# A change to a kernel

A Trainium2 kernel in raw Bass. Each change is traced through the code before it is run; then its result is given, and at the end why.

## The inputs

From the reference program:

~~~python
kernel_name = 'mk_lm_tower_d1_tok_ids768_r4_5d402c'
~~~

The reference program's inputs, by name, type and shape:

~~~text
x: int32 [2, 1024]
mask_BS_f1_0: float32 [2, 1024]
L0_tok_W3: float32 [64, 5, 3]
L0_tok_W5: float32 [64, 5, 5]
L0_tok_W7: float32 [64, 5, 7]
L0_tok_ln_gamma: float32 [192]
L0_tok_ln_beta: float32 [192]
L0_attn_qkv_w: float32 [2304, 192]
L0_attn_qkv_b: float32 [2304]
L0_attn_proj_w: float32 [192, 768]
L0_attn_proj_b: float32 [192]
L0_ffn_gumbel_weights: float32 [3]
L0_ffn_n1l_g: float32 [192]
L0_ffn_n1l_b: float32 [192]
L0_ffn_n1s_g: float32 [192]
L0_ffn_n1s_b: float32 [192]
L0_ffn_w_qkv: float32 [192, 576]
L0_ffn_w_proj: float32 [192, 192]
L0_ffn_b_proj: float32 [192]
L0_ffn_n2l_g: float32 [192]
L0_ffn_n2l_b: float32 [192]
L0_ffn_n2s_g: float32 [192]
L0_ffn_n2s_b: float32 [192]
L0_ffn_w_fc1: float32 [192, 768]
L0_ffn_b_fc1: float32 [768]
L0_ffn_w_fc2: float32 [768, 192]
L0_ffn_b_fc2: float32 [192]
~~~

## The kernel

This version passes the check below. Parts that the changes do not touch are left out, as marked.

~~~python
from contextlib import ExitStack
import concourse.bass as bass
from concourse import mybir
F32 = mybir.dt.float32
F32R = mybir.dt.float32r
BF16 = mybir.dt.bfloat16
I32 = mybir.dt.int32
ALU = mybir.AluOpType
ACT = mybir.ActivationFunctionType
AX = mybir.AxisListType
P = 128
B = 2
S = 1024
N = B * S
C = 192
CH = C - P
TB = N // P
KB = S // P
HALF = S // 2
H = 12
D1 = 64
D2 = 16
PAIRS = H // 2
MROW = 96
KC = MROW + 2
CONV_ROWS = 99
# ... lines 27 to 30 left out
NROT = 3
NP = 4
def tower(nc, a, out):
    with ExitStack() as ctx:
        def sb(name, shape, dt=F32):
            return ctx.enter_context(nc.sbuf_tensor(name, shape, dt))
        def sem(name):
            return ctx.enter_context(nc.semaphore(name))
        PS = ctx.enter_context(nc.psum_tensor("PS", [P, 8, HALF], F32))
# ... lines 40 to 42 left out
        HT = sb("HT", [P, TB, C])
        XAh = sb("XAh", [P, N], F32R)
        XAl = sb("XAl", [P, N], F32R)
        XC = sb("XC", [P, N], F32R)
        BIG = sb("BIG", [P, 12288])
        QK = sb("QK", [P, 8 * S], F32R)
        PA = sb("PA", [P, 6 * S])
        TQ = sb("TQ", [P, S])
        HH = sb("HH", [P, S], F32R)
        LL = sb("LL", [P, S], F32R)
        V1 = sb("V1", [P, B, KB, P])
        WRAW = sb("WRAW", [P, 2, 3, P])
        WH = sb("WH", [P, 2, 3, P], F32R)
        WL = sb("WL", [P, 2, 3, P], F32R)
        WP1 = sb("WP1", [P, 2, PAIRS, C])
        WP2 = sb("WP2", [MROW, B, 2, C])
        MZ = sb("MZ", [P, 2, KB, P], BF16)
        MC = sb("MC", [P, 2, KB])
        DEN = sb("DEN", [P, HALF])
        REC = sb("REC", [P, HALF])
        ORAW = sb("ORAW", [P, HALF])
# ... lines 64 to 73 stand in the diff
        qks = sb("qks", [P, 1])
        bvc = sb("bvc", [P, PAIRS])
        maskc = sb("maskc", [P, TB])
# ... lines 77 to 79 left out
        rows = sb("rows", [P, 5, C])
        bias1 = sb("bias1", [P, C])
        bias2 = sb("bias2", [P, B, C])
        biasM = sb("biasM", [P, B, C])
# ... lines 84 to 87 left out
        def q2_of(u):
            return QK[:, (4 + u % 2) * S:(5 + u % 2) * S]
        def k2_of(u):
            return QK[:, (6 + u % 2) * S:(7 + u % 2) * S]
# ... lines 92 to 95 left out
        def prob(i):
            return PA[:, (i % NP) * S:(i % NP + 1) * S]
        def psum_of(u):
            return PA[:, (NP + u % 2) * S:(NP + 1 + u % 2) * S]
        OT = BIG[:, :].rearrange("p (b h x n) -> p b h x n", b=B, h=PAIRS, x=2)
        Y = BIG[:, 0:TB * C].rearrange("p (t c) -> p t c", t=TB)
        NT = BIG[:, TB * C:TB * C + TB * 2 * P].rearrange("p (t c) -> p t c", t=TB)
        V2W = D2 + 1
        V2 = BIG[:, 6144:6144 + B * KB * H * V2W].rearrange("p (b t h d) -> p b t h d", b=B, t=KB, h=H)
        O2S = [BIG[:, 9600 + 256 * i:9856 + 256 * i] for i in range(2)]
        HB = BIG[:, 3072:3072 + 3 * FB * HALF].rearrange("p (e m n) -> p e m n", e=3, m=FB)
        V2S = V1[:, 0, :, :].rearrange("p a b -> p (a b)")[:, 0:3 * KB * V2W].rearrange("p (u t d) -> p u t d", u=3, t=KB)
        O2U = [x[0:MROW, :].bitcast(F32).rearrange("p (g n) -> p g n", g=2) for x in (XAh, XAl)]
        R2 = [x.rearrange("p (b n) -> p b n", b=B) for x in (XC[0:MROW, :].bitcast(F32), BIG[0:MROW, 7168:9216])]
        O2 = BIG[0:MROW, 3072:3072 + 4 * S].rearrange("p (g b n) -> p g b n", g=2, b=B)
# ... lines 111 to 113 left out
        W2R = BIG[:, 9408:9408 + 6 * C]
        W2h = QK[:, 6 * S:6 * S + 6 * C]
        W2l = [QK[:, 6 * S + 6 * C:6 * S + 9 * C], WL[:, :, :, :].rearrange("p a b c -> p (a b c)")[:, 0:3 * C]]
# ... lines 117 to 123 stand in the diff
        RD = nc.dram_tensor("RD", [2, B, H // 2, S], F32, kind="Internal").ap()
        phase_done = sem("phase_done")
        loads = sem("loads")
        dve_step = sem("dve_step")
        act_step = sem("act_step")
        pool_step = sem("pool_step")
        consts = sem("consts")
# ... lines 131 to 136 stand in the diff
        xt_high = sem("xt_high")
        xt_t = sem("xt_t")
        xt_low = sem("xt_low")
# ... lines 140 to 144 left out
        rowmax = sem("rowmax")
# ... lines 146 to 148 left out
        rot_done = sem("rot_done")
        pv_done = sem("pv_done")
        psum_step = sem("psum_step")
        o_copied = sem("o_copied")
        rec_done = sem("rec_done")
        ot_done = sem("ot_done")
# ... lines 155 to 158 left out
        proj_ready = sem("proj_ready")
        proj_used = sem("proj_used")
# ... lines 161 to 179 left out
        def barrier(eng, name):
            nphase[name] = nphase.get(name, 0) + 1
# ... lines 182 to 187 stand in the diff
        def unit_tiles(j, var):
            t = []
# ... lines 190 to 207 left out
        START = [PRO, PRO + BODY0 - BODY, PRO + BODY0 + (PAIRS - 2) * BODY]
        tile_no = [{key_of(t): START[var] + n for n, t in enumerate(t for j in range(4) for t in unit_tiles(j, var))}
                   for var in (FIRST, MID, LAST)]
        R1 = START[LAST] + len(tile_no[LAST])
# ... lines 212 to 219 left out
        VBLK = [range(0, 3), range(3, 6), range(6, 8)]
# ... lines 221 to 224 left out
        def _(sp):
            for dst, src in [(PA[0:CONV_ROWS, 0:N].bitcast(I32), a["windows"]), (PA[0:CONV_ROWS, N:N + C], a["convw"]),
                             (vocab[:, :], a["vocab"]), (maskc[:, :], a["mask"]), (identF[:, :], a["ident"]),
                             (gcols[:, :, :, :, :].rearrange("p a b c d -> p (a b c d)"), a["gcols"]),
                             (qks[:, :], a["qks"]), (bvc[:, :], a["bvc"]), (b1c[:, :], a["b1c"]),
                             (WP1[:, :, :, :].rearrange("p a b c -> p (a b c)"), a["wp1"]),
                             (WP2[:, 0, :, :].rearrange("p b c -> p (b c)"), a["wp2"]),
# ... lines 232 to 239 stand in the diff
                sp.wait_ge(ll_done, nth)
                mb, mc = moved_b[k % 2], moved_c[k % 2]
                for dst, src, sem_ in [(q_of(k)[0:D1], HH[0:D1], mb), (q_of(k)[D1:P], LL[0:D1], mb),
                                       (k_of(k)[0:D1], HH[D1:P], mb), (k_of(k)[D1:P], HH[D1:P], mb),
                                       (q2_of(k)[0:D1], HH[0:D1], mc), (k2_of(k)[0:D1], LL[D1:P], mc)]:
                    sp.dma_start(dst.bitcast(F32), src.bitcast(F32)).then_inc(sem_, 16)
# ... lines 246 to 260 left out
                    move(j, nth)
            body1(0, FIRST)
# ... lines 263 to 272 stand in the diff
                for part in range(2):
                    sp.dma_start(k3_of(k)[2 * D2 * part:2 * D2 * part + 2 * D2].bitcast(F32),
                                 KD[b, h, D2 * part:D2 * part + D2].unsqueeze(0).broadcast_to([2, D2, S]))\
                        .then_inc(loaded3[k % 3], 16)
            for n, (m, b) in enumerate(M2):
                sp.wait_ge(q2_high, 2 * n + 2)
                sp.wait_ge(q2_low, 2 * n + 2)
                dst = (QD if m < 2 else KD)[b, 6 * (m % 2):6 * (m % 2) + 6]
                sp.dma_start(dst[:, 0:D2, :], HS[n % 2][0:MROW].bitcast(F32)).then_inc(q2_stored[n % 2], 16)
# ... lines 282 to 333 left out
            for i in range(2):
                sp.wait_ge(o2_stored[i], 64 * (H + 1))
            gather(1, 3, 6)
            sums(1)
            sp.dma_start(PA[:, 4 * FB * C:4 * FB * C + 2 * F], a["wfc1"]).then_inc(w_loaded, 16)
            sp.wait_ge(w_loaded, 32)
# ... lines 340 to 347 stand in the diff
            sp.wait_ge(stored, 16 * TB)
            barrier(sp, "sp")
        @block.gpsimd
        def _(pool):
            nc.gpsimd.memset(ones[:, :], 1.0).then_inc(consts, 1)
            nc.gpsimd.memset(MZ[:, :, :, :], 0.0).then_inc(consts, 1)
            pool.wait_ge(loads, 16 * 13)
            nc.gpsimd.tensor_scalar(WP2[:, 1, :, :], WP2[:, 0, :, :], gw[0:MROW, 0:1], None, ALU.mult).then_inc(pool_step, 1)
            nc.gpsimd.tensor_scalar(bias2[:, 1, :], rows[:, 3, :], gw[:, 0:1], None, ALU.mult).then_inc(pool_step, 1)
# ... lines 357 to 364 stand in the diff
                    u = 4 * p + j
                    for i in range(1, KB):
                        pool.wait_ge(rot_done, number(var, p, (j, "C", 1, i)) + 1)
                        if i == 1:
                            pool.wait_ge(rec_done, 4 * u + 4)
                            nc.gpsimd.tensor_tensor(psum_of(j), prob(0), prob(1), ALU.add).then_inc(psum_step, 1)
                        else:
                            pool.wait_ge(psum_step, NP + 7 * u + i - 1)
                            nc.gpsimd.tensor_tensor(psum_of(j), prob(i), psum_of(j), ALU.add).then_inc(psum_step, 1)
            body1(0, FIRST)
# ... lines 375 to 392 stand in the diff
                stage_v(u % 2, u // 2, u)
            def body2(it, last):
# ... lines 395 to 400 left out
            body2(H // 3 - 1, True)
            pool.wait_ge(w_loaded, 48)
            w = PA[:, 0:FB * C]
# ... lines 404 to 411 stand in the diff
            act.wait_ge(loads, 16 * 13)
            for t in range(TB):
# ... lines 414 to 439 stand in the diff
            def t_half(k, hh, hcol, n):
                take(n)
                nc.scalar.activation(TQ[:, HALF * hh:HALF * hh + HALF], rotT[k % NROT], ACT.Identity,
                                     scale=qks[:, 0:1], bias=qkbs[:, hcol:hcol + 1]).then_inc(rot_done, 1)
            def v_tile(k, b, part, n):
                take(n)
                blk = VBLK[part]
                nc.scalar.activation(V1[:, b, blk[0]:blk[-1] + 1, :].rearrange("p t d -> p (t d)"),
                                     rotT[k % NROT][:, 0:P * len(blk)], ACT.Copy).then_inc(rot_done, 1)
# ... lines 449 to 489 left out
            def copy_o(u):
                act.wait_ge(pv_done, NP + KB * (u + 1))
                act.wait_ge(ot_done, 2 * u + 2)
                nc.scalar.activation(ORAW[:, :], psO, ACT.Copy).then_inc(o_copied, 1)
            body1(0, FIRST)
            with act.Fori(1, PAIRS - 1) as p:
# ... lines 496 to 507 stand in the diff
                    if hh == 0 and n >= 2:
                        act.wait_ge(q2_stored[n % 2], 32 * (n // 2))
                    nc.scalar.activation(HS[n % 2][0:MROW, HALF * hh:HALF * hh + HALF], PS[0:MROW, (2 * n + hh) % 4, :],
                                         ACT.Identity, scale=0.25 if m < 2 else 1.0).then_inc(q2_high, 1)
# ... lines 512 to 521 left out
            def body2(it, last):
                for j in range(6):
                    u = 6 * it + j
                    k = ROT2 * j + PRO2
                    for i in range(KB):
                        if i == 7:
                            if not (last and j == 5):
                                for hh in range(2):
                                    act.wait_ge(rot_ready, base + it * 6 * ROT2 + k + 1)
                                    nc.scalar.activation(q3_of(j + 1)[MROW:MROW + 2, HALF * hh:HALF * hh + HALF],
                                                         rotT[k % NROT][MROW:MROW + 2, :], ACT.Copy).then_inc(rot_done, 1)
                                    k += 1
                        for hh in range(2):
                            act.wait_ge(rot_ready, base + it * 6 * ROT2 + k + 1)
                            if hh == 0:
                                act.wait_ge(pv_done, PV1 - NP + KB * u + i + 1)
                            nc.scalar.activation(prob(i)[:, HALF * hh:HALF * hh + HALF], rotT[k % NROT], ACT.Exp)\
                                .then_inc(rot_done, 1)
                            k += 1
# ... lines 541 to 550 stand in the diff
                    for m in range(FB):
                        act.wait_ge(fc1_ready, nh + 1)
# ... lines 553 to 559 left out
        def _(dve):
            cnt = [0]
            def link(ins):
                cnt[0] += 1
                ins.then_inc(dve_step, 1)
                dve.wait_ge(dve_step, cnt[0])
# ... lines 566 to 593 stand in the diff
            nc.vector.tensor_scalar(E, PA[0:CONV_ROWS, 0:N].bitcast(I32), vocab[0:CONV_ROWS, 0:1], None, ALU.is_equal)\
                .then_inc(conv_in, 1)
            link(nc.vector.tensor_copy(identB[:, :], identF[:, :]))
            dve.wait_ge(pool_step, 5)
            for i, heads, ch in ((1, HKEEP[1] * D2, KEEP[1]), (2, HKEEP[2] * D2, KEEP[2])):
                w = WP2[0:heads, 1, 0, 0:ch]
                note(nc.vector.scalar_tensor_tensor(out=w, in0=WP2[0:heads, 0, 0, 0:ch], scalar=gw[0:heads, i:i + 1], in1=w,
                                                    op0=ALU.mult, op1=ALU.add))
                for bias, r in ((bias2, 3), (biasM, 4)):
# ... lines 603 to 645 stand in the diff
                nc.vector.tensor_copy(WH[:, :, :, :], WRAW[:, :, :, :]).then_inc(wh_done, 1)
                dve.wait_ge(wh_done, 2 * p + 2)
                nc.vector.tensor_tensor(WL[:, :, :, :], WRAW[:, :, :, :], WH[:, :, :, :].bitcast(F32), ALU.subtract)\
                    .then_inc(wl_done, 1)
            def parts(u, n):
                dve.wait_ge(rot_done, n + 1)
                nc.vector.tensor_copy(HH[:, :], TQ[:, :]).then_inc(hh_done, 1)
# ... lines 653 to 723 left out
                body1(p, MID)
            body1(PAIRS - 1, LAST)
# ... lines 726 to 752 stand in the diff
                    if hh == 0 and n >= 2:
                        dve.wait_ge(q2_stored[n % 2], 32 * (n // 2))
                    s = slice(HALF * hh, HALF * hh + HALF)
                    nc.vector.scalar_tensor_tensor(out=LS[n % 2][0:MROW, s], in0=PS[0:MROW, (2 * n + hh) % 4, :],
                                                   scalar=0.25 if m < 2 else 1.0, in1=HS[n % 2][0:MROW, s].bitcast(F32),
                                                   op0=ALU.mult, op1=ALU.subtract).then_inc(q2_low, 1)
# ... lines 759 to 804 left out
            Zh, Zl = QK[0:MROW, 4 * F:5 * F], QK[0:MROW, 5 * F:6 * F]
            link(nc.vector.tensor_copy(Mh, raw))
# ... lines 807 to 831 stand in the diff
            barrier(dve, "dve")
        @block.tensor
# ... lines 834 to 858 stand in the diff
            def a_tile(k, b, hd, hh):
                for c, (x, w, r) in enumerate(CHUNKS):
                    mm = pe.matmul(rotT[k % NROT], w[:, r, hd, :], x[:, S * b + HALF * hh:S * b + HALF * hh + HALF],
                                   start=(c == 0), stop=(c == len(CHUNKS) - 1))
                mm.then_inc(rot_ready, 1)
            def v_tile(k, b, part):
                for x_, t in enumerate(VBLK[part]):
                    for c, (x, w, r) in enumerate(CHUNKS):
                        mm = pe.matmul(rotT[k % NROT][:, P * x_:P * x_ + P], x[:, S * b + P * t:S * b + P * t + P],
                                       w[:, r, 2, :], start=(c == 0), stop=(c == len(CHUNKS) - 1))
                mm.then_inc(rot_ready, 1)
            def m_tile(k, j, hh):
                for i in range(4):
                    mm = pe.matmul(rotT[k % NROT][:, P * i:P * i + P], MZ[:, j % 2, 4 * hh + i, :], identB[:, :],
                                   start=True, stop=True)
                mm.then_inc(rot_ready, 1)
            def b_tile(q, k_, i, n):
                pe.wait_ge(rowmax, n - 1)
                for hh in range(2):
                    mm = pe.matmul(scoreB[i % 2][:, hh, :], q[:, P * i:P * i + P], k_[:, HALF * hh:HALF * hh + HALF],
# ... lines 879 to 884 stand in the diff
                a_tile(n, 0, n // 2, n % 2)
            for part in range(3):
# ... lines 887 to 889 left out
            for i in range(KB):
                if i < 2:
                    for hh in range(2):
                        mm = pe.matmul(scoreB[i % 2][:, hh, :], q_of(0)[:, P * i:P * i + P],
# ... lines 894 to 903 left out
            def pv(j, i, u):
# ... lines 905 to 907 left out
                for lo in range(2):
                    half = lo if odd == 0 else 1 - lo
                    mm = pe.matmul(psO[D1 * lo:D1 * lo + D1, :], V1[:, b, i, D1 * odd:D1 * odd + D1],
# ... lines 911 to 964 left out
            def pv_wait(j, i, p, var):
                pe.wait_ge(rot_done, number(var, p, (j, "C", 1, i)) + 1)
# ... lines 967 to 970 left out
            pv_wait(3, KB - 1, PAIRS - 1, LAST)
            pv(3, KB - 1, 4 * PAIRS - 1)
# ... lines 973 to 994 stand in the diff
                m, b = M2[n // 2]
                if n >= 4:
                    pe.wait_ge(q2_low, n - 3)
                for c, (x, w, o) in enumerate(CH2):
                    mm = pe.matmul(PS[0:MROW, n % 4, :], w[:, o + MROW * m:o + MROW * m + MROW],
                                   x[:, S * b + HALF * (n % 2):S * b + HALF * (n % 2) + HALF], start=(c == 0), stop=(c == 4))
                mm.then_inc(q2_ready, 1)
            for t in range(TB):
                if t >= 4:
                    pe.wait_ge(q2_high, 16 + t - 3)
                for c, (x, w, o) in enumerate(CH2):
                    mm = pe.matmul(PS[:, 4 + t % 4, 0:C], x[:, P * t:P * t + P], w[:, o + 2 * C:o + 3 * C],
# ... lines 1007 to 1013 stand in the diff
                    pe.wait_ge(loaded3[n // KB], LOADS3)
                b_tile(q3_of(n // KB), k3_of(n // KB), n % KB, KB * UB + n)
            pe.wait_ge(mz_ready, UB + 2)
            pe.wait_ge(q2_high, 16 + TB)
            for hh in range(2):
                m_tile(hh, 0, hh)
            pe.wait_ge(rot_done, R1 + PRO2)
            def pv2(j, i, u):
# ... lines 1022 to 1024 left out
                for g in range(4):
                    mm = pe.matmul(psO[32 * g:32 * g + V2W, 0:256], V2S[:, j % 3, i, :], prob(i)[:, 256 * g:256 * g + 256],
                                   start=(i == 0), stop=(i == KB - 1))
                mm.then_inc(pv_done, 1)
            def body2(it, last):
                base = R1 + it * 6 * ROT2
                for j in range(6):
                    u = 6 * it + j
                    k = ROT2 * j + PRO2
                    for i in range(KB):
# ... lines 1035 to 1046 left out
                        for hh in range(2):
                            pe.wait_ge(rot_done, base + k - NROT + 1)
                            mm = pe.matmul(rotT[k % NROT], k3_of(j)[0:KC, P * i:P * i + P],
# ... lines 1050 to 1060 left out
                pe.wait_ge(rot_done, base + kk[1] + 1)
# ... lines 1062 to 1065 left out
            body2(H // 3 - 1, True)
            pe.wait_ge(rowmax, KB * 2 * UB)
            pe.wait_ge(o2_copied, 2 * H + 1)
# ... lines 1069 to 1087 stand in the diff
            HALFW = [(XAh[0:MROW], Mh[0:MROW], 0), (XAl[0:MROW], Mh[0:MROW], 0), (XAh[0:MROW], Ml[0:MROW], 0)]
            THIRD = [(XAh[0:MROW], Zh, 0), (XAl[0:MROW], Zh, 0), (XAh[0:MROW], Zl, 0)]
            pe.wait_ge(pool_step, 5 + 3)
            nh = 0
            for g in range(4):
                evals = [0] if g < 2 else [0, 1, 2]
                for e in evals:
                    chunks = (FULL, HALFW, THIRD)[e]
                    for m in range(FB):
                        if nh >= 4:
                            pe.wait_ge(fc1_used, nh - 3)
                        for c, (x, w, o) in enumerate(chunks):
                            mm = pe.matmul(PS[:, nh % 4, :], w[:, o + P * m:o + P * m + P], x[:, HALF * g:HALF * g + HALF],
# ... lines 1101 to 1129 left out
    for at in (0, 64):
# ... lines 1131 to 1148 left out
    for s_, n_ in ((1, "n1"), (2, "n2")):
# ... lines 1150 to 1185 left out
~~~

## The check

Each version is built for the chip and then run in the instruction-level simulator with its race detector on. The run must end, and the outputs must be finite and agree with the reference within bounds. A version can fail by a data race, a semaphore race, a deadlock, NaN or inf, wrong values, a read of memory that it has not written, or a refusal by the build. The simulator fills memory that was never written with NaN and refuses most reads of bytes that still belong to an earlier tile.

## Change 1, to the kernel above

~~~diff
--- before.py
+++ after.py
@@ -64,10 +64,11 @@
         identF = sb("identF", [P, P])
         identB = sb("identB", [P, P], BF16)
         ones = sb("ones", [P, D1])
-        STAT = sb("STAT", [P, TB, 6])
-        MV = sb("MV", [P, TB, 2])
-        SD = sb("SD", [P, TB])
-        RS = sb("RS", [P, TB])
+        STAT = sb("STAT", [P, 5, TB, 6])
+        MV = sb("MV", [P, 5, TB, 2])
+        SD = sb("SD", [P, 5, TB])
+        RS = sb("RS", [P, 5, TB])
+        NB = sb("NB", [P, 5, TB])
         gcols = sb("gcols", [P, 3, B, 2, 2])
         qkb = sb("qkb", [P, 2])
         qkbs = sb("qkbs", [P, 2])
@@ -117,7 +118,11 @@
         HS = [HH[:, :], PA[:, 4 * S:5 * S].bitcast(F32R)]
         LS = [LL[:, :], PA[:, 5 * S:6 * S].bitcast(F32R)]
         M2 = [(m, b) for m in (0, 2, 1, 3) for b in range(B)]
-        XS = V1[:, :, :, :].rearrange("p b t d -> p (b t d)")
+        def xs(stage, g, c):
+            at = PA[:, 4 * S:6 * S] if stage == 0 else V1[:, :, :, :].rearrange("p b t d -> p (b t d)")
+            return at[:, (2 * (g % 2) + c) * HALF:(2 * (g % 2) + c + 1) * HALF]
+        def xbank(stage, g, c):
+            return PS[:, (4 if stage else 0) + 2 * (g % 2) + c, :]
         QD = nc.dram_tensor("QD", [B, H, 2 * D2, S], F32, kind="Internal").ap()
         KD = nc.dram_tensor("KD", [B, H, 2 * D2, S], F32, kind="Internal").ap()
         OD = nc.dram_tensor("OD", [B, H, V2W, S], F32, kind="Internal").ap()
@@ -131,6 +136,12 @@
         conv_in = sem("conv_in")
         conv_out = sem("conv_out")
         h0_ready = sem("h0_ready")
+        bias_ready = sem("bias_ready")
+        rs_ready = sem("rs_ready")
+        norm_done = sem("norm_done")
+        affine_done = sem("affine_done")
+        twice_done = sem("twice_done")
+        ht_ready = sem("ht_ready")
         var_ready = sem("var_ready")
         std_ready = sem("std_ready")
         tr_done = sem("tr_done")
@@ -182,6 +193,13 @@
             eng.drain().then_inc(phase_done, 1)
             eng.wait_ge(phase_done, 5 * nphase[name])
         block = ctx.enter_context(nc.Block())
+        LN = [(HT, HT, 1e-12), (HT, NT, 1e-5), (HT, Y, 1e-5), (Y, NT, 1e-5), (Y, NT, 1e-5)]
+        DOUBLE = [(0, 0), (0, 1), (1, 0), (0, 2), (1, 1), (0, 3), (1, 2), (1, 3)]
+        ITEMS = [[(j, g) for j, g in DOUBLE], [(2 + j, g) for j, g in DOUBLE], [(4, g) for g in range(4)]]
+        ITEM0 = [0, 8, 16]
+        TAKE = [{4: [0], 6: [1], 7: [2, 3]}, {4: [0], 6: [1], 7: [2, 3]}, {1: [0], 2: [1], 3: [2, 3]}]
+        def normed(stage, j, g):
+            return 4 * (ITEM0[stage] + ITEMS[stage].index((j, g)) + 1)
         BSLOT = [0, 0, 1, 2, 2, 2, 1, 0]
         PRO = 9
         FIRST, MID, LAST = range(3)
@@ -232,8 +250,6 @@
                              (gw[:, :], a["gw"].partition_broadcast(P)),
                              (rows[:, :, :], a["rows"].partition_broadcast(P))]:
                 sp.dma_start(dst, src).then_inc(loads, 16)
-            barrier(sp, "sp")
-            barrier(sp, "sp")
             sp.dma_start(WRAW[:, :, :, :].rearrange("p a b c -> p (a b c)"), a["w1"][0]).then_inc(raw1, 16)
             sp.dma_start(qkb[:, :], a["qkb"][0]).then_inc(raw1, 16)
             def move(k, nth):
@@ -263,10 +279,8 @@
             with sp.Fori(1, PAIRS - 1) as p:
                 body1(p, MID)
             body1(PAIRS - 1, LAST)
-            barrier(sp, "sp")
-            barrier(sp, "sp")
+            sp.wait_ge(norm_done, normed(1, 3, 3))
             sp.dma_start(W2R, a["w2qkv"]).then_inc(w_loaded, 16)
-            barrier(sp, "sp")
             def load3(b, h, k):
                 sp.dma_start(q3_of(k)[0:4 * D2].bitcast(F32), QD[b, h].unsqueeze(0).broadcast_to([2, 2 * D2, S]))\
                     .then_inc(loaded3[k % 3], 16)
@@ -340,8 +354,6 @@
             reciprocals_out(1)
             reciprocals_in(1)
             sp.dma_start(PA[:, 0:FB * C], a["wfc2"]).then_inc(w_loaded, 16)
-            barrier(sp, "sp")
-            barrier(sp, "sp")
             for t in range(TB):
                 sp.wait_ge(fc2_used, t + 1)
                 sp.dma_start(out[P * t:P * t + P, :], HT[:, t, :]).then_inc(stored, 16)
@@ -357,8 +369,34 @@
             nc.gpsimd.tensor_scalar(biasM[:, 1, :], rows[:, 4, :], gw[:, 0:1], None, ALU.mult).then_inc(pool_step, 1)
             nc.gpsimd.tensor_copy(bias2[:, 0, :], rows[:, 3, :]).then_inc(pool_step, 1)
             nc.gpsimd.tensor_copy(biasM[:, 0, :], rows[:, 4, :]).then_inc(pool_step, 1)
-            barrier(pool, "pool")
-            barrier(pool, "pool")
+            pool.wait_ge(pool_step, 5)
+            for i in range(2):
+                nc.gpsimd.memset(q2_of(i)[D1:P].bitcast(F32), 0.0).then_inc(consts, 1)
+                nc.gpsimd.memset(k2_of(i)[D1:P].bitcast(F32), 0.0).then_inc(consts, 1)
+            pool.wait_ge(consts, 6)
+            for i in range(2):
+                nc.gpsimd.memset(k2_of(i)[MROW:MROW + 2].bitcast(F32), 1.0).then_inc(consts, 1)
+            pool.wait_ge(consts, 8)
+            naff = [0]
+            def affine(g):
+                pool.wait_ge(norm_done, normed(0, 0, g))
+                blocks = HT[:, 4 * g:4 * g + 4, :]
+                for r, op in ((0, ALU.mult), (1, ALU.add)):
+                    naff[0] += 1
+                    nc.gpsimd.tensor_tensor(blocks, blocks, rows[:, r, :].unsqueeze(1).broadcast_to([P, 4, C]), op)\
+                        .then_inc(affine_done, 1)
+                    pool.wait_ge(affine_done, naff[0])
+            def twice(stage, j, g):
+                pool.wait_ge(norm_done, normed(stage, j, g))
+                nc.gpsimd.tensor_copy(NT[:, 4 * g:4 * g + 4, C:2 * P], NT[:, 4 * g:4 * g + 4, P:C]).then_inc(twice_done, 1)
+            for j, g in ITEMS[0]:
+                if j == 0:
+                    affine(g)
+                else:
+                    twice(0, 1, g)
+            pool.wait_ge(bias_ready, 1)
+            nc.gpsimd.tensor_tensor(HT[:, :, :], HT[:, :, :], bias1[:, :].unsqueeze(1).broadcast_to([P, TB, C]), ALU.add)\
+                .then_inc(ht_ready, 1)
             pool.sem_inc(psum_step, NP)
             def body1(p, var):
                 for j in range(4):
@@ -375,18 +413,24 @@
             with pool.Fori(1, PAIRS - 1) as p:
                 body1(p, MID)
             body1(PAIRS - 1, LAST)
-            barrier(pool, "pool")
+            pool.wait_ge(norm_done, normed(1, 2, 0))
+            pool.wait_ge(psum_step, NP + 7 * 2 * H)
             for i in range(3):
                 nc.gpsimd.memset(q3_of(i)[D1:P].bitcast(F32), 0.0).then_inc(consts, 1)
                 nc.gpsimd.memset(k3_of(i)[D1:P].bitcast(F32), 0.0).then_inc(consts, 1)
-            pool.wait_ge(consts, 4 + 6)
+            pool.wait_ge(consts, 8 + 6)
             for i in range(3):
                 nc.gpsimd.memset(k3_of(i)[MROW:MROW + 2].bitcast(F32), 1.0).then_inc(consts, 1)
-            barrier(pool, "pool")
-            barrier(pool, "pool")
+            pool.wait_ge(consts, 8 + 9)
+            for g in range(4):
+                twice(1, 3, g)
+            pool.wait_ge(tr_done, 8)
             nc.gpsimd.memset(V2[:, :, :, :, D2:V2W], 1.0).then_inc(consts, 1)
             pool.wait_ge(q2_high, 16 + TB)
-            pool.wait_ge(consts, 4 + 9 + 1)
+            pool.wait_ge(consts, 8 + 9 + 1)
+            for b in range(B):
+                nc.gpsimd.tensor_tensor(HT[:, KB * b:KB * b + KB, :], HT[:, KB * b:KB * b + KB, :],
+                                        biasM[:, b, :].unsqueeze(1).broadcast_to([P, KB, C]), ALU.add).then_inc(ht_ready, 1)
             def stage_v(b, h, k):
                 nc.gpsimd.tensor_copy(V2S[:, k % 3, :, :], V2[:, b, :, h, :]).then_inc(v2s_ready, 1)
             for u in range(3):
@@ -404,8 +448,10 @@
             for i in range(3):
                 nc.gpsimd.tensor_scalar(PA[:, (i + 1) * FB * C:(i + 2) * FB * C], w, gw[:, i:i + 1], None, ALU.mult)\
                     .then_inc(pool_step, 1)
-            barrier(pool, "pool")
-            barrier(pool, "pool")
+            for g in range(4):
+                twice(2, 4, g)
+            pool.wait_ge(ht_ready, 3)
+            nc.gpsimd.tensor_tensor(HT[:, :, :], HT[:, :, :], Y[:, :, :], ALU.add).then_inc(ht_ready, 1)
             barrier(pool, "pool")
         @block.scalar
         def _(act):
@@ -414,26 +460,35 @@
                 act.wait_ge(conv_out, t // 2 * 2 + 2)
                 nc.scalar.activation(HT[:, t, :], PS[:, t // 2, 256 * (t % 2):256 * (t % 2) + C], ACT.Identity,
                                      scale=maskc[:, t:t + 1]).then_inc(h0_ready, 1)
-            nstd = [0]
-            def std():
-                nstd[0] += 1
-                act.wait_ge(var_ready, nstd[0])
-                nc.scalar.activation(SD[:, :], SD[:, :], ACT.Sqrt).then_inc(std_ready, 1)
-            std()
-            std()
-            barrier(act, "act")
             nx = [0]
-            def transposed(stage):
-                for g in range(4):
-                    nx[0] += 1
-                    act.wait_ge(tr_done, nx[0])
-                    cols = slice(HALF * g, HALF * g + HALF)
-                    for c, dst in ((0, XAh), (1, XC)):
-                        nc.scalar.activation(dst[:, cols], PS[:, 2 * (g % 2) + c, :], ACT.Identity,
-                                             scale=gcols[:, stage, g // 2, c, 0:1], bias=gcols[:, stage, g // 2, c, 1:2])\
-                            .then_inc(xt_high, 1)
-            transposed(0)
-            barrier(act, "act")
+            def x_parts(stage, g):
+                nx[0] += 1
+                act.wait_ge(tr_done, nx[0])
+                if g >= 2:
+                    act.wait_ge(xt_low, 2 * (nx[0] - 2))
+                cols = slice(HALF * g, HALF * g + HALF)
+                for c, dst in ((0, XAh), (1, XC)):
+                    for to, s_ in ((xs(stage, g, c), xt_t), (dst[:, cols], xt_high)):
+                        nc.scalar.activation(to, xbank(stage, g, c), ACT.Identity, scale=gcols[:, stage, g // 2, c, 0:1],
+                                             bias=gcols[:, stage, g // 2, c, 1:2]).then_inc(s_, 1)
+            def layer_norms(stage):
+                def deviation(k):
+                    j, g = ITEMS[stage][k]
+                    act.wait_ge(var_ready, ITEM0[stage] + k + 1)
+                    sd = SD[:, j, 4 * g:4 * g + 4]
+                    nc.scalar.activation(sd, sd, ACT.Sqrt).then_inc(std_ready, 1)
+                deviation(0)
+                for k, (j, g) in enumerate(ITEMS[stage]):
+                    if k + 1 < len(ITEMS[stage]):
+                        deviation(k + 1)
+                    act.wait_ge(rs_ready, ITEM0[stage] + k + 1)
+                    src, dst, _ = LN[j]
+                    for t in range(4 * g, 4 * g + 4):
+                        nc.scalar.activation(dst[:, t, 0:C], src[:, t, :], ACT.Identity, scale=RS[:, j, t:t + 1],
+                                             bias=NB[:, j, t:t + 1]).then_inc(norm_done, 1)
+                    for g_ in TAKE[stage].get(k, []):
+                        x_parts(stage, g_)
+            layer_norms(0)
             act.sem_inc(o_copied, 1)
             def take(n):
                 act.wait_ge(rot_ready, n + 1)
@@ -496,12 +551,7 @@
                 body1(p, MID)
             body1(PAIRS - 1, LAST)
             copy_o(4 * PAIRS - 1)
-            barrier(act, "act")
-            std()
-            std()
-            barrier(act, "act")
-            transposed(1)
-            barrier(act, "act")
+            layer_norms(1)
             for n, (m, b) in enumerate(M2):
                 for hh in range(2):
                     act.wait_ge(q2_ready, 2 * n + hh + 1)
@@ -541,10 +591,7 @@
             with act.Fori(0, H // 3 - 1) as it:
                 body2(it, False)
             body2(H // 3 - 1, True)
-            std()
-            barrier(act, "act")
-            transposed(2)
-            barrier(act, "act")
+            layer_norms(2)
             nh = 0
             for g in range(4):
                 for e in range(1 if g < 2 else 3):
@@ -566,28 +613,45 @@
             def note(ins):
                 cnt[0] += 1
                 ins.then_inc(dve_step, 1)
-            nln = [0]
-            def stats(src, eps):
-                for t in range(TB):
-                    note(nc.vector.bn_stats(STAT[:, t, :], src[:, t, :]))
-                dve.wait_ge(dve_step, cnt[0])
-                for t in range(TB):
-                    note(nc.vector.bn_aggr(MV[:, t, :], STAT[:, t, :]))
-                dve.wait_ge(dve_step, cnt[0])
-                nln[0] += 1
-                nc.vector.tensor_scalar(SD[:, :], MV[:, :, 1], eps, None, ALU.add).then_inc(var_ready, 1)
-                dve.wait_ge(std_ready, nln[0])
-                link(nc.vector.reciprocal(RS[:, :], SD[:, :]))
-            def twice():
-                link(nc.vector.tensor_copy(NT[:, :, C:2 * P], NT[:, :, P:C]))
-            def normalise(dst, src):
-                for t in range(TB):
-                    note(nc.vector.tensor_scalar(dst[:, t, 0:C], src[:, t, :], MV[:, t, 0:1], RS[:, t:t + 1],
-                                                 ALU.subtract, ALU.mult))
-                dve.wait_ge(dve_step, cnt[0])
+            nx = [0]
+            def x_low(stage, g):
+                nx[0] += 1
+                n = nx[0]
+                cols = slice(HALF * g, HALF * g + HALF)
+                dve.wait_ge(xt_high, 2 * n - 1)
+                nc.vector.tensor_tensor(XAl[:, cols], xs(stage, g, 0), XAh[:, cols].bitcast(F32), ALU.subtract)\
+                    .then_inc(xt_low, 1)
+                dve.wait_ge(xt_high, 2 * n)
+                nc.vector.tensor_tensor(XC[64:P, cols], xs(stage, g, 1)[64:P], XC[64:P, cols].bitcast(F32), ALU.subtract)\
+                    .then_inc(xt_low, 1)
+            def layer_norms(stage, before):
+                def stats(k):
+                    j, g = ITEMS[stage][k]
+                    before(j, g)
+                    src, _, eps = LN[j]
+                    blocks = range(4 * g, 4 * g + 4)
+                    for t in blocks:
+                        note(nc.vector.bn_stats(STAT[:, j, t, :], src[:, t, :]))
+                    dve.wait_ge(dve_step, cnt[0])
+                    for t in blocks:
+                        note(nc.vector.bn_aggr(MV[:, j, t, :], STAT[:, j, t, :]))
+                    dve.wait_ge(dve_step, cnt[0])
+                    nc.vector.tensor_scalar(SD[:, j, 4 * g:4 * g + 4], MV[:, j, 4 * g:4 * g + 4, 1], eps, None, ALU.add)\
+                        .then_inc(var_ready, 1)
+                stats(0)
+                for k, (j, g) in enumerate(ITEMS[stage]):
+                    if k + 1 < len(ITEMS[stage]):
+                        stats(k + 1)
+                    cols = slice(4 * g, 4 * g + 4)
+                    dve.wait_ge(std_ready, ITEM0[stage] + k + 1)
+                    link(nc.vector.reciprocal(RS[:, j, cols], SD[:, j, cols]))
+                    nc.vector.scalar_tensor_tensor(out=NB[:, j, cols], in0=MV[:, j, cols, 0], scalar=-1.0, in1=RS[:, j, cols],
+                                                   op0=ALU.mult, op1=ALU.mult).then_inc(rs_ready, 1)
+                    for g_ in TAKE[stage].get(k, []):
+                        x_low(stage, g_)
             dve.wait_ge(loads, 16 * 13)
             E = QK[0:CONV_ROWS, 0:N]
-            WS = WH[:, :, :, :].rearrange("p a b c -> p (a b c)")[0:CONV_ROWS, 0:C]
+            WS = HH[0:CONV_ROWS, 0:C]
             link(nc.vector.tensor_copy(WS, PA[0:CONV_ROWS, N:N + C]))
             link(nc.vector.tensor_tensor(WS[64:CONV_ROWS], PA[64:CONV_ROWS, N:N + C], WS[64:CONV_ROWS].bitcast(F32),
                                          ALU.subtract))
@@ -603,43 +667,14 @@
                     note(nc.vector.scalar_tensor_tensor(out=bias[:, 1, 0:ch], in0=rows[:, r, 0:ch], scalar=gw[:, i:i + 1],
                                                         in1=bias[:, 1, 0:ch], op0=ALU.mult, op1=ALU.add))
                 dve.wait_ge(dve_step, cnt[0])
-            dve.wait_ge(h0_ready, TB)
-            stats(HT, 1e-12)
-            normalise(HT, HT)
-            g3 = rows[:, 0, :].unsqueeze(1).broadcast_to([P, TB, C])
-            b3 = rows[:, 1, :].unsqueeze(1).broadcast_to([P, TB, C])
-            link(nc.vector.tensor_tensor(HT[:, :, :], HT[:, :, :], g3, ALU.mult))
-            link(nc.vector.tensor_tensor(HT[:, :, :], HT[:, :, :], b3, ALU.add))
-            stats(HT, 1e-5)
-            normalise(NT, HT)
-            twice()
-            barrier(dve, "dve")
-            nx = [0]
-            def transposed(stage):
-                for g in range(4):
-                    nx[0] += 1
-                    n = nx[0]
-                    cols = slice(HALF * g, HALF * g + HALF)
-                    t = [XS[:, (2 * (g % 2) + c) * HALF:(2 * (g % 2) + c + 1) * HALF] for c in range(2)]
-                    if g >= 2:
-                        dve.wait_ge(xt_low, 2 * (n - 2))
-                    for c in range(2):
-                        dve.wait_ge(xt_high, 2 * (n - 1) + c + 1)
-                        nc.vector.tensor_scalar(t[c], PS[:, 2 * (g % 2) + c, :], gcols[:, stage, g // 2, c, 0:1],
-                                                gcols[:, stage, g // 2, c, 1:2], ALU.mult, ALU.add).then_inc(xt_t, 1)
-                    dve.wait_ge(xt_t, 2 * n)
-                    nc.vector.tensor_tensor(XAl[:, cols], t[0], XAh[:, cols].bitcast(F32), ALU.subtract).then_inc(xt_low, 1)
-                    nc.vector.tensor_tensor(XC[64:P, cols], t[1][64:P], XC[64:P, cols].bitcast(F32), ALU.subtract)\
-                        .then_inc(xt_low, 1)
-                dve.wait_ge(xt_low, 2 * nx[0])
-            transposed(0)
-            for i in range(2):
-                note(nc.vector.memset(q2_of(i)[D1:P].bitcast(F32), 0.0))
-                note(nc.vector.memset(k2_of(i)[D1:P].bitcast(F32), 0.0))
-            dve.wait_ge(dve_step, cnt[0])
-            for i in range(2):
-                nc.vector.memset(k2_of(i)[MROW:MROW + 2].bitcast(F32), 1.0).then_inc(consts, 1)
-            barrier(dve, "dve")
+            dve.wait_ge(proj_ready, 1)
+            nc.vector.tensor_tensor(bias1[:, :], PS[:, 7, 0:C], rows[:, 2, :], ALU.add).then_inc(bias_ready, 1)
+            def before0(j, g):
+                if j == 0:
+                    dve.wait_ge(h0_ready, 4 * g + 4)
+                else:
+                    dve.wait_ge(affine_done, 2 * g + 2)
+            layer_norms(0, before0)
             def split_w(p):
                 dve.wait_ge(raw1, 32 * p + 32)
                 nc.vector.tensor_scalar(qkbs[:, :], qkb[:, :], qks[:, 0:1], None, ALU.mult).then_inc(wh_done, 1)
@@ -726,27 +761,25 @@
             for q in range(4):
                 recip(4 * PAIRS - 1, q, number(LAST, PAIRS - 1, (3, "D", 0, 0)))
             outputs(4 * PAIRS - 1, 3, PAIRS - 1)
-            barrier(dve, "dve")
-            dve.wait_ge(proj_ready, 1)
-            link(nc.vector.tensor_tensor(bias1[:, :], PS[:, 7, 0:C], rows[:, 2, :], ALU.add))
-            for t in range(TB):
-                link(nc.vector.tensor_tensor(HT[:, t, :], HT[:, t, :], bias1[:, :], ALU.add))
-                dve.wait_ge(proj_ready, t + 2)
-                nc.vector.tensor_tensor(HT[:, t, :], PS[:, t % 7, 0:C], HT[:, t, :], ALU.add).then_inc(proj_used, 1)
-            dve.wait_ge(proj_used, TB)
-            stats(HT, 1e-5)
-            normalise(Y, HT)
-            stats(Y, 1e-5)
-            normalise(NT, Y)
-            twice()
-            barrier(dve, "dve")
+            def before1(j, g):
+                if j == 2:
+                    for t in range(4 * g, 4 * g + 4):
+                        dve.wait_ge(proj_ready, t + 2)
+                        note_used(nc.vector.tensor_tensor(HT[:, t, :], PS[:, t % 4, 0:C], HT[:, t, :], ALU.add))
+                    dve.wait_ge(proj_used, used[0])
+                else:
+                    dve.wait_ge(norm_done, normed(1, 2, g))
+            used = [0]
+            def note_used(ins):
+                used[0] += 1
+                ins.then_inc(proj_used, 1)
+            dve.wait_ge(ht_ready, 1)
+            layer_norms(1, before1)
             dve.wait_ge(w_loaded, 16)
             link(nc.vector.tensor_copy(W2h, W2R))
             for i in range(2):
                 s = slice(3 * C * i, 3 * C * i + 3 * C)
                 nc.vector.tensor_tensor(W2l[i], W2R[:, s], W2h[:, s].bitcast(F32), ALU.subtract).then_inc(wl_done, 1)
-            transposed(1)
-            barrier(dve, "dve")
             for n, (m, b) in enumerate(M2):
                 for hh in range(2):
                     dve.wait_ge(q2_high, 2 * n + hh + 1)
@@ -807,25 +840,17 @@
             link(nc.vector.tensor_tensor(Ml, raw, Mh.bitcast(F32), ALU.subtract))
             scale_outputs(1)
             dve.wait_ge(dve_step, cnt[0])
-            for t in range(TB):
-                dve.wait_ge(proj_ready, TB + 1 + t + 1)
-                nc.vector.tensor_tensor(Y[:, t, :], PS[:, t % 8, 0:C], Y[:, t, :], ALU.add).then_inc(proj_used, 1)
             note(nc.vector.memset(Zh[64:MROW].bitcast(F32), 0.0))
             note(nc.vector.memset(Zl[64:MROW].bitcast(F32), 0.0))
             note(nc.vector.tensor_copy(Zh[0:64], Mh[0:64, 0:F].bitcast(F32)))
             note(nc.vector.tensor_copy(Zl[0:64], Ml[0:64, 0:F].bitcast(F32)))
-            dve.wait_ge(proj_used, 2 * TB)
-            stats(Y, 1e-5)
-            normalise(NT, Y)
-            twice()
-            link(nc.vector.tensor_tensor(HT[:, :, :], HT[:, :, :], Y[:, :, :], ALU.add))
-            for b in range(B):
-                note(nc.vector.tensor_tensor(HT[:, KB * b:KB * b + KB, :], HT[:, KB * b:KB * b + KB, :],
-                                             biasM[:, b, :].unsqueeze(1).broadcast_to([P, KB, C]), ALU.add))
-            dve.wait_ge(dve_step, cnt[0])
-            barrier(dve, "dve")
-            transposed(2)
-            barrier(dve, "dve")
+            def before2(j, g):
+                for t in range(4 * g, 4 * g + 4):
+                    dve.wait_ge(proj_ready, TB + 1 + t + 1)
+                    note_used(nc.vector.tensor_tensor(Y[:, t, :], PS[:, t % 4, 0:C], Y[:, t, :], ALU.add))
+                dve.wait_ge(proj_used, used[0])
+            layer_norms(2, before2)
+            dve.wait_ge(ht_ready, 4)
             for t in range(TB):
                 dve.wait_ge(fc2_ready, t + 1)
                 nc.vector.tensor_tensor(HT[:, t, :], PS[:, 4 + t % 4, 0:C], HT[:, t, :], ALU.add).then_inc(fc2_used, 1)
@@ -834,25 +859,29 @@
         def _(pe):
             pe.wait_ge(conv_in, 1)
             pe.wait_ge(dve_step, 2)
-            WS = WH[:, :, :, :].rearrange("p a b c -> p (a b c)")[0:CONV_ROWS, 0:C]
+            WS = HH[0:CONV_ROWS, 0:C]
             for t in range(TB):
                 pe.matmul(PS[:, t // 2, 256 * (t % 2):256 * (t % 2) + C], QK[0:CONV_ROWS, P * t:P * t + P], WS,
                           start=True, stop=True).then_inc(conv_out, 1)
-            barrier(pe, "pe")
+            pe.wait_ge(h0_ready, TB)
+            for p in range(PAIRS):
+                mm = pe.matmul(PS[:, 7, 0:C], bvc[:, p:p + 1].broadcast_to([P, P]), WP1[:, 0, p, :],
+                               start=(p == 0), stop=(p == PAIRS - 1))
+            mm.then_inc(proj_ready, 1)
             nx = [0]
-            def transposed():
-                n0 = nx[0]
-                for g in range(4):
-                    if g >= 2:
-                        pe.wait_ge(xt_t, 2 * (n0 + g - 1))
-                    for tb in range(4):
-                        pe.transpose(PS[:, 2 * (g % 2), P * tb:P * tb + P], NT[:, 4 * g + tb, 0:P], identF[:, :])
-                        c2 = NT[:, 4 * g + tb, P:2 * P]
-                        mm = pe.transpose(PS[:, 2 * (g % 2) + 1, P * tb:P * tb + P], c2, identF[:, :])
-                    mm.then_inc(tr_done, 1)
-                nx[0] += 4
-            transposed()
-            barrier(pe, "pe")
+            def transpose(stage, g):
+                nx[0] += 1
+                pe.wait_ge(twice_done, nx[0])
+                if g >= 2:
+                    pe.wait_ge(xt_high, 2 * (nx[0] - 2))
+                for tb in range(4):
+                    cols = slice(P * tb, P * tb + P)
+                    pe.transpose(xbank(stage, g, 0)[:, cols], NT[:, 4 * g + tb, 0:P], identF[:, :])
+                    mm = pe.transpose(xbank(stage, g, 1)[:, cols], NT[:, 4 * g + tb, P:2 * P], identF[:, :])
+                mm.then_inc(tr_done, 1)
+            for g in range(4):
+                transpose(0, g)
+            pe.wait_ge(xt_low, 8)
             def free(n):
                 pe.wait_ge(rot_done, n - NROT + 1)
             CHUNKS = [(XAh, WH, 0), (XAl, WH, 0), (XAh, WL, 0), (XC, WH, 1), (XC, WL, 1)]
@@ -879,6 +908,7 @@
                                    start=True, stop=True)
                 mm.then_inc(b_ready, 1)
             pe.wait_ge(wl_done, 1)
+            pe.wait_ge(bias_ready, 1)
             for n in range(4):
                 if n == 3:
                     free(n)
@@ -973,22 +1003,22 @@
             k = tile_no[LAST][(3, "D", 0, 0)]
             free(k)
             den(k, 3, 4 * PAIRS - 1)
-            barrier(pe, "pe")
-            for p in range(PAIRS):
-                mm = pe.matmul(PS[:, 7, 0:C], bvc[:, p:p + 1].broadcast_to([P, P]), WP1[:, 0, p, :],
-                               start=(p == 0), stop=(p == PAIRS - 1))
-            mm.then_inc(proj_ready, 1)
+            pe.wait_ge(rowmax, KB * 2 * H)
             for t in range(TB):
                 b, half, blk = t // KB, t % KB // 4, t % 4
-                if t >= 7:
-                    pe.wait_ge(proj_used, t - 6)
+                if t % KB == 0:
+                    pe.wait_ge(ot_done, 2 + 2 * (2 * H - 2 + 2 * b))
+                if t >= 4:
+                    pe.wait_ge(proj_used, t - 3)
                 for p in range(PAIRS):
-                    mm = pe.matmul(PS[:, t % 7, 0:C], OT[:, b, p, half, P * blk:P * blk + P], WP1[:, half, p, :],
+                    mm = pe.matmul(PS[:, t % 4, 0:C], OT[:, b, p, half, P * blk:P * blk + P], WP1[:, half, p, :],
                                    start=(p == 0), stop=(p == PAIRS - 1))
                 mm.then_inc(proj_ready, 1)
-            barrier(pe, "pe")
-            transposed()
-            barrier(pe, "pe")
+            pe.wait_ge(rot_done, R1)
+            pe.wait_ge(o_copied, 1 + 2 * H)
+            for g in range(4):
+                transpose(1, g)
+            pe.wait_ge(xt_low, 16)
             CH2 = [(XAh, W2h, 0), (XAl, W2h, 0), (XAh, W2l[0], 0), (XC, W2h, 3 * C), (XC, W2l[1], 0)]
             pe.wait_ge(wl_done, PAIRS + 2)
             for n in range(16):
@@ -1007,7 +1037,7 @@
                                    start=(c == 0), stop=(c == 4))
                 mm.then_inc(q2_ready, 1)
             UB = 2 * H
-            pe.wait_ge(consts, 4 + 9 + 1)
+            pe.wait_ge(consts, 8 + 9 + 1)
             pe.wait_ge(q2_low, 16)
             for n in range(AHEAD):
                 if n % KB == 0:
@@ -1069,19 +1099,19 @@
             pe.wait_ge(ot_done, 2 + 2 * UB + 2)
             def proj2(t, g):
                 b, blk = t // KB, t % KB
-                return pe.matmul(PS[:, t % 8, 0:C], O2[:, g, b, P * blk:P * blk + P], WP2[:, b, g, :],
+                return pe.matmul(PS[:, t % 4, 0:C], O2[:, g, b, P * blk:P * blk + P], WP2[:, b, g, :],
                                  start=(g == 0), stop=(g == 1))
-            for t in range(8):
+            for t in range(4):
                 proj2(t, 0)
             pe.wait_ge(ot_done, 2 + 2 * UB + 4)
             for t in range(TB):
-                if t >= 8:
-                    pe.wait_ge(proj_used, TB + t - 7)
+                if t >= 4:
+                    pe.wait_ge(proj_used, TB + t - 3)
                     proj2(t, 0)
                 proj2(t, 1).then_inc(proj_ready, 1)
-            barrier(pe, "pe")
-            transposed()
-            barrier(pe, "pe")
+            for g in range(4):
+                transpose(2, g)
+            pe.wait_ge(xt_low, 24)
             Mh, Ml = QK[:, 0:2 * F], QK[:, 2 * F:4 * F]
             Zh, Zl = QK[0:MROW, 4 * F:5 * F], QK[0:MROW, 5 * F:6 * F]
             FULL = [(XAh, Mh, 0), (XAl, Mh, 0), (XAh, Ml, 0), (XC, Mh, F), (XC, Ml, F)]
~~~

### Trace

1. Hunks in order.
- Buffers: STAT, MV, SD, RS gain an axis of 5; NB is new.
- XS gives way to `xs` (PA 4S:6S in stage 0, V1 later) and `xbank` (banks 0-3, then 4-7).
- New semaphores: bias_ready, rs_ready, norm_done, affine_done, twice_done, ht_ready.
- Tables LN, ITEMS, TAKE, `normed`.
- SP: barriers dropped; W2R load waits norm_done.
- Pool: takes the q2/k2 memsets (consts up to 8), affine, twice, HT adds.
- ACT: normalises with RS and NB, writes xs and XAh/XC.
- DVE: statistics per group of four blocks, x_low, adds in `before1`/`before2`; WS moves to HH.
- PE: bias matmul moved early into bank 7, transposes per group, projections in banks t%4, barriers dropped.

2. Do the constants of consts agree? Pool: ones and MZ 2, four memsets 6, two more 8, then 6, 3 and 1, making 18. PE waits `8 + 9 + 1` = 18. They agree. The q2/k2 memsets end before affine by `pool.wait_ge(consts, 8)`, and PE gets there only through twice_done, so its reads are ordered. The memset columns 4S:8S miss E, which is QK 0:2S.

3. Can stage 0 deadlock? The items are (0,0),(0,1),(1,0),(0,2),(1,1),(0,3),(1,2),(1,3). DVE runs stats(0), stats(1), then rs_ready 1. stats(2) needs affine_done 2, so Pool needs norm_done 4, which ACT gives at k=0 after rs_ready 1. Middle: stats(4) needs affine_done 4, so norm_done 8, which is ACT k=1. stats(7) needs affine_done 8, so norm item 5 (24), which is ACT k=5. x_parts(0) at k=4 needs tr_done 1, from twice after item 2. At k=7, x_parts(3) needs xt_low 4, from x_low(1) at DVE k=6. Every wait is met.

4. Bank 7 in stage 0: conv writes it at t=14,15 and ACT reads it. PE's bias matmul follows `pe.wait_ge(h0_ready, TB)`. DVE reads under proj_ready 1, and PE waits bias_ready before its rot tiles. Transposes touch only banks 0-3. No conflict.

5. New operands: NB is a DVE op over SBUF inputs in the same quadrant; ACT takes RS and NB as [P,1] scale and bias. Pool touches only SBUF. WS in HH has its last reader, conv, finished before `parts` rewrites HH. xs in PA 4096:6144 misses the conv windows and convw, which end at 2240, and Pool's psum_of writes come after PE's xt_low 8 wait. The HT += bias1 add follows twice(0,1,3), hence norm_done 32: no normalisation still reads HT. Legal and ordered.

6. Does x_low read a finished xs? It waits xt_high 2n-1, and the xs activation precedes that one in ACT's queue. The Trainium skill's PSUM material calls ACT's queue strict FIFO, and the increment rides on the later engine instruction.

7. Stage 1 aliasing. OT fills BIG: b=0 at 0:6144, b=1 at 6144:12288. Y (0:3072) is written by item (2,0) after rs_ready 9, which DVE gives after stats(1), whose `before1` waits proj_ready through t=7. All b=0 reads are then over. NT columns 3072:6144 are b=0 also. NT group 3 (6144:7168) belongs to b=1; it is item 7, after the adds for t=12..15 in item 5. The lookahead of one item covers this. W2R waits norm_done 64. V2's memset waits tr_done 8, past the last NT read there.

8. Stage 1 progress: PE t=15 needs proj_used 12, given by item (2,2) at DVE k=2. DVE k=4 adds group 3 before x_low(0). Banks 4-7 are guarded by rot_done R1 and o_copied 25. The first projection waits ot_done 46 (22 units) and t=8 waits 50. Whether b=0 is complete at 46 hangs on a unit mapping in omitted lines; all 24 units give 50.

9. Stage 2 aliasing: is the same lookahead enough? `O2 = BIG[0:MROW, 3072:3072 + 4 * S]` in (g b n): g0b0 3072:4096, g0b1 4096:5120, g1b0 5120:6144, g1b1 6144:7168. NT block t starts at 3072 + 256t. PE's `proj2(t, 0)` for t=8..15 reads g0b1; t=12 reads 4608:4736, t=13 4736:4864, t=14 4864:4992, t=15 4992:5120.

10. ACT's item 0, (4,0), writes NT 3072:4096 after rs_ready 17. That follows stats(1), so proj_ready through t=7: its g0b0 readers are done. Closed by `before2`'s wait for t=4..7.

11. Item 1, (4,1), writes NT blocks 4..7 with `dst[:, t, 0:C]`: 4096:4288, 4352:4544, 4608:4800, 4864:5056. ACT waits var_ready 19 (deviation of item 2) and rs_ready 18. DVE issues rs_ready 18 at k=1, after stats(2). `before2(4,2)` waits proj_ready 17+t+1 for t=8..11, and proj_used reaches 28. Nothing in that chain waits for t=12..15.

12. Could another wait order them? PE at t=12 needs proj_used 25 and at t=15 needs 28; these let PE start, not ACT wait. ACT's first tr_done wait in this stage is x_parts(0) at k=1, placed after item 1's four activations. Pool's twice does not gate ACT's item 1. The PE stage barrier that stood between projection and normalisation's successors is gone, and the old wait on all of proj_used (`2 * TB`) before any statistics is deleted. So ACT's writes to 4608:4800 and 4864:5056, rows 0..95 included, are unordered with PE reads by t=12..15. In usual timing PE may well finish first, since statistics, Sqrt and reciprocal lie between, but no semaphore says so.

13. Remaining places. Item 2 writes g1b0 (5120:6144), whose readers t<8 are finished. Item 3 writes g1b1 after rs_ready 20, behind stats(3) and proj_ready for t=15, so it is safe. Transposes of stage 2 use banks 4-7, distinct from the projection's 0-3. ht_ready: 1, plus 2, plus the final add makes 4, as DVE waits; the final HT add follows twice(2,4,3), so Y is complete.

14. Weighing: counts and progress hold; values would be right on likely timing. The unordered pair of steps 11 and 12 rests wholly on printed lines and should be caught by the race detector whatever the timing. The forecast is a data race on BIG between ACT's NT write for group 1 and PE's read of O2 for b=1.

Verdict before the run: it fails with a data race (chance of passing: 8 in 100).

### Result

The version failed with a data race.

~~~text
RaceCondition: Single-core race (core 0)
WRITE(BIG) without proper synchronization with prior op READ(BIG) which is PE instruction #4591, but this WRITE is only synchronized with PE instructions through #4590.
Prior Instruction I-9581 :  PE Matmult wait:S[proj_used]>=25 out=[dt.float32@PS_set:[[4096, 128], [1, 192]]] in=[dt.float32@WP2_set+384:[[768, 96], [1, 192]], dt.float32@BIG_set+4608:[[12288, 96], [1, 128]]] start_tensor_calc=True stop_tensor_calc=False tile_size=(128, 128) tile_position=(0, 0) 
Current Instruction I-3531 : ACT Activation out=[dt.float32@BIG_set+4608:[[12288, 128], [1, 192]]] in=[dt.float32@BIG_set+1152:[[12288, 128], [1, 192]], dt.float32@NB_set+70:[[80, 128], [1, 1]], dt.float32@RS_set+70:[[80, 128], [1, 1]], 0] func=ActivationFunctionType.Identity  update:S[norm_done]++1
~~~

## Trying a fix

Step 11 found this: BIG 4608 and `RS_set+70` identify ACT's block 6, item (4,1); PE #4591, `proj_used` 25, is `proj2(12, 0)`. ACT must wait for `proj_ready` 33 before group 1, which no printed wait supplies; waiting there leaves DVE's lookahead alone.

~~~diff
--- before.py
+++ after.py
@@ -483,4 +483,6 @@
                         deviation(k + 1)
                     act.wait_ge(rs_ready, ITEM0[stage] + k + 1)
+                    if (j, g) == (4, 1):
+                        act.wait_ge(proj_ready, 2 * TB + 1)
                     src, dst, _ = LN[j]
                     for t in range(4 * g, 4 * g + 4):
~~~

PE raises `proj_ready` 1 + 16 + 16 = 33 times, and the last rise follows every O2 read. No deadlock arises: t=15 needs `proj_used` 28, which DVE's stats(2) supplies before `rs_ready` 18, without ACT's item 1. Groups 0, 2 and 3 are already ordered. The remaining risk is a second fault in the later feed-forward part or in the left-out tails, which this race may have hidden. Chance of passing: 85 in 100.

The patched version passed the check.

The run confirms the repair; it was not run on a chip. The patch cures the fault, since the thirty-third rise of `proj_ready` follows the last O2 read. It gives up the overlap of ACT's item (4,1) with PE's last projections. "ACT must wait for `proj_ready` 33 before group 1" is too wide: blocks 4 and 5 were already ordered, block 6 needs 31, and only block 7 needs 33.

## Why change 1 failed

A write over the input of another engine's compute instruction must be ordered after that read, for instance by its own wait or a chain of waits on a count that the last reader of those bytes, or a later compute instruction or drain of that reader's engine, raises. The rule comes from the message and the code. Before the change, `dve.wait_ge(proj_used, 2 * TB)` held all of stage 2's statistics, and so the writes to NT, which DVE then made itself in `normalise(NT, Y)`, behind every projection. The change gives those writes to ACT. The Trainium skill's architecture overview calls unsynchronised access by independent engines a real hazard, so a chip could read overwritten operands and give wrong sums.

The trace in hindsight. Steps 9, 11 and 12 decided it, and they hold: the reads by t=12..15 lie under blocks 6 and 7, and ACT's chain stops at t=11.

Step 8 left the unit mapping behind `ot_done` 46 to omitted lines. The patched version keeps that wait, so the check accepts it. The stage 1 overlap of Y and NT with OT, closed in step 7, also stays there and passes. That real timing would let PE finish first (steps 12 and 14) is a guess, not run.

To carry over. When a whole-stage wait becomes per-group waits and the output overlays another engine's input, compute for each group the bytes it writes and the last reader index over them. Then check that the awaited count covers that reader, since output blocks and input blocks may have different strides.
